# A change to a kernel

A Trainium2 kernel in raw Bass. Each change is traced through the code before it is run; then its result is given, and at the end why.

## The inputs

From the reference program:

~~~python
kernel_name = 'mk_seq_postln_d2_jaxref_r8_d6b08e'
~~~

The reference program's inputs, by name, type and shape:

~~~text
L0_attn_embedding: float32 [4, 1024, 128]
L0_attn_Wq: float32 [128, 128]
L0_attn_bq: float32 [128]
L0_attn_Wk: float32 [128, 128]
L0_attn_bk: float32 [128]
L0_attn_Wv: float32 [128, 128]
L0_attn_bv: float32 [128]
L0_attn_Wo: float32 [128, 128]
L0_attn_bo: float32 [128]
L0_ffn_wqkv: float32 [2, 128, 1536]
L0_ffn_q_scale: float32 [2, 64]
L0_ffn_k_scale: float32 [2, 64]
L0_ffn_wo: float32 [2, 512, 128]
L0_ffn_ln_g: float32 [2, 128]
L0_ffn_ln_b: float32 [2, 128]
L0_ffn_w1: float32 [2, 128, 682]
L0_ffn_b1: float32 [2, 682]
L0_ffn_w2: float32 [2, 341, 128]
L0_ffn_b2: float32 [2, 128]
L1_attn_ln_w: float32 [128]
L1_attn_ln_b: float32 [128]
L1_attn_w_q: float32 [128, 128]
L1_attn_w_kv: float32 [128, 256]
L1_attn_w_o: float32 [128, 128]
L1_attn_theta: float32 []
L1_ffn_w_gate: int32 [384, 128]
L1_ffn_w_up: int32 [384, 128]
L1_ffn_w_down: int32 [128, 384]
~~~

## The kernel

This version passes the check below. Parts that the changes do not touch are left out, as marked.

~~~python
from contextlib import ExitStack
import numpy as np
import concourse.bass as bass
from concourse import mybir
ACT = mybir.ActivationFunctionType
ALU = mybir.AluOpType
AX = mybir.AxisListType
F32 = mybir.dt.float32
BF16 = mybir.dt.bfloat16
I32 = mybir.dt.int32
P = 128
B = 4
S = 1024
# ... lines 14 to 16 left out
CH = 512
CT = CH // P
H = 16
HD = D // H
# ... lines 21 to 34 left out
QUADS = HD * (HD + 1) // 2
# ... lines 36 to 40 left out
class Step:
    def __init__(self, eng, sem, per, i, passed=None):
        self.eng, self.sem, self.per, self.i, self.n, self.passed = eng, sem, per, i, 0, passed
    def done(self, ins):
        self.n += 1
        ins.then_inc(self.sem, 1)
    def wait(self):
        self.eng.wait_ge(self.sem, self.per * self.i + self.n)
    def then_wait(self, ins):
        self.done(ins)
        self.wait()
# ... lines 52 to 55 left out
        self.nc, self.ctx, self.tag, self.handles = nc, ctx, tag, []
        self.signals = ctx if signals is None else signals
    def sb(self, name, shape, dt=F32):
        return self.ctx.enter_context(self.nc.sbuf_tensor(f"{self.tag}_{name}", shape, dt))
    def ps(self, name, shape, dt=F32):
        return self.ctx.enter_context(self.nc.psum_tensor(f"{self.tag}_{name}", shape, dt))
    def sem(self, name):
        handle = self.nc.alloc_semaphore(name=f"{self.tag}_{name}")
        if not self.handles:
            self.signals.callback(self.clear)
        self.handles.append(handle)
        return handle
    def clear(self):
        self.nc.all_engine_barrier()
        self.nc.clear_and_free_semaphores(self.handles)
        self.nc.all_engine_barrier()
    def sems(self, name, n=2):
        return [self.sem(f"{name}{k}") for k in range(n)]
class Landing:
    def __init__(self, s, name, per):
        self.sems, self.count = s.sems(name), 16 * per
    def all(self, eng):
        for sem in self.sems:
            eng.wait_ge(sem, self.count)
class Kept:
    LOADS = 8 + 2 * (5 + 14) + 5 + 3
    def __init__(self, nc, ctx, early):
        s = Scope(nc, ctx, "kept")
        self.nc = nc
        self.ident_in, self.arrived, self.ready = s.sem("ident_in"), s.sem("arrived"), s.sem("ready")
        self.ident = s.sb("ident", [P, P])
        self.wqkv = s.sb("wqkv", [P, 3 * D])
        self.wo = s.sb("wo", [P, D])
        self.gain, self.bias = s.sb("gain", [P, 1]), s.sb("bias", [P, 1])
        self.raw = s.sb("raw", [P, 3, 3 * P], I32)
        self.cast = s.sb("cast", [P, 3, 3 * P])
        self.angles_in, self.tables_ready, self.trig_ready, self.rope_ready = (
            s.sem(n) for n in ("angles_in", "tables_ready", "trig_ready", "rope_ready"))
        self.spread, self.rope_turned, self.rope_taken, self.mixer_ready = (
            s.sem(n) for n in ("spread", "rope_turned", "rope_taken", "mixer_ready"))
        self.mix_turned, self.mix_taken, self.dve_step, self.pool_step = (
            s.sem(n) for n in ("mix_turned", "mix_taken", "dve_step", "pool_step"))
        self.th = s.sb("th", [P, 8])
        self.pos = s.sb("pos", [P, S // P])
        self.basef = s.sb("basef", [P, HD // 2])
        self.hi16 = s.sb("hi16", [P, 1], BF16)
        self.ang = s.sb("ang", [P, 4, S // P, HD // 2])
        self.trig = s.sb("trig", [P, 2, S // P, HD // 2])
        self.rt = s.sb("rt", [P, 4, S // P, HD])
        self.rope = s.sb("rope", [P, 2, S])
# ... lines 106 to 112 stand in the diff
        self.token_rows = s.sb("token_rows", [P, TILES, D])
        self.mixer_in = {"N": s.sb("N", [P, 2, CT, D]), "HT": s.sb("HT", [P, 2, CH]), "mhalf": s.sb("mhalf", [P, CT]),
                         "stats": s.sb("stats", [P, CT, 6]), "mv": s.sb("mv", [P, 2, 2, CT, 2])}
        self.mixer_in.update({n: s.sb(n, [P, 2, 2, CT]) for n in ("veps", "rstd", "shift")})
        s = Scope(nc, early, "early")
        self.ident16 = s.sb("ident16", [P, P], BF16)
        self.mask32 = s.sb("mask32", [P, 2, 2, P])
        self.mask = s.sb("mask", [P, 2, 2, P], BF16)
        self.wo0 = s.sb("wo0", [P, D])
        self.bo0 = s.sb("bo0", [P, D])
        self.local = [{"wqkv": s.sb(f"wqkv{n}", [P, 3 * INNER]), "wo": s.sb(f"lwo{n}", [P, PAIRS, D]),
                       "scales": s.sb(f"scales{n}", [P, 2, WD]), "tab": s.sb(f"tab{n}", [P, 4, S // P, WD])} for n in range(2)]
        self.ffn = [{"wg": s.sb(f"wg{n}", [P, HIDDEN]), "wu": s.sb(f"wu{n}", [P, HIDDEN]), "wd": s.sb(f"wd{n}", [P, 3, D]),
                     "own": s.sb(f"own{n}", [P, 8]), "b2r": s.sb(f"b2r{n}", [P, D])} for n in range(2)]
        self.rows = s.sb("rows", [P, 2, S // P, H, HD])
    def load_ident(self, eng, a):
        eng.dma_start(self.ident[:, :], a["ident"]).then_inc(self.ident_in, 16)
    def load(self, eng, a, share):
        def bring(dst, src):
            eng.dma_start(dst, src).then_inc(self.arrived, 16)
        if share == 0:
            bring(self.wo0[:, :], a["L0_attn_Wo"])
            bring(self.bo0[:, :], row_of(a["L0_attn_bo"]))
            for g in range(2):
                rows = slice(WINDOW * g, WINDOW * g + WINDOW)
                bring(self.mask32[rows, :, 0, 0:WINDOW], a["mask"][0:WINDOW, 0:2, WINDOW:2 * WINDOW])
                bring(self.mask32[rows, :, 0, WINDOW:P], a["mask"][0:WINDOW, 0:2, 0:WINDOW])
                bring(self.mask32[rows, :, 1, :], a["mask"][WINDOW:P, 0:2, WINDOW:3 * WINDOW])
            for layer in range(2):
                k = self.local[layer]
                bring(k["wqkv"][:, :], a["L0_ffn_wqkv"][layer])
                bring(k["scales"][:, 0, :], row_of(a["L0_ffn_q_scale"][layer]))
                bring(k["scales"][:, 1, :], row_of(a["L0_ffn_k_scale"][layer]))
                bring(k["tab"][:, :, :, :], a["rotary"])
                bring(k["wo"][:, :, :], a["L0_ffn_wo"][layer].rearrange("(a p) d -> p a d", p=P))
        elif share < 3:
            layer = share - 1
            k, w1, b1, w2 = self.ffn[layer], a["L0_ffn_w1"][layer], a["L0_ffn_b1"][layer], a["L0_ffn_w2"][layer]
            bring(k["wg"][:, :], w1[:, HIDDEN:2 * HIDDEN])
            bring(k["wu"][:, :], w1[:, 0:HIDDEN])
            for t in range(3):
                m = min(P, HIDDEN - t * P)
                bring(k["wd"][0:m, t, :], w2[t * P:t * P + m, :])
                bring(k["own"][0:m, t:t + 1], column_of(b1[HIDDEN + t * P:HIDDEN + t * P + m]))
                bring(k["own"][0:m, 3 + t:4 + t], column_of(b1[t * P:t * P + m]))
            bring(k["own"][:, 6:7], column_of(a["L0_ffn_ln_g"][layer]))
            bring(k["own"][:, 7:8], column_of(a["L0_ffn_ln_b"][layer]))
            bring(k["b2r"][:, :], row_of(a["L0_ffn_b2"][layer]))
        else:
            bring(self.wqkv[:, 0:D], a["L1_attn_w_q"])
# ... lines 163 to 169 left out
    def prepare_tables(self, pool, layer):
        pool.wait_ge(self.arrived, 16 * self.LOADS)
        nc, half_d, k = self.nc, WD // 2, self.local[layer]
        for z in range(2):
# ... lines 174 to 176 left out
            for f in range(2):
                mine, other = slice(f * half_d, (f + 1) * half_d), slice((1 - f) * half_d, (2 - f) * half_d)
# ... lines 179 to 185 left out
    def angles(self, dve):
        nc, th, ang, basef, hi16 = self.nc, self.th, self.ang, self.basef, self.hi16
        nt, quarter = S // P, HD // 2
        dve.wait_ge(self.angles_in, 16 * 3)
        su = Step(dve, self.dve_step, 0, 0)
        DIV = 220.0
        q0, ql, rem, fr = th[:, 1:2], th[:, 2:3], th[:, 3:4], th[:, 4:5]
        su.then_wait(nc.vector.tensor_scalar(q0, th[:, 0:1], 1.0 / DIV, None, ALU.mult))
        su.then_wait(nc.vector.tensor_copy(hi16[:, :], q0))
        su.then_wait(nc.vector.tensor_tensor(ql, q0, hi16[:, :], ALU.subtract))
        su.then_wait(nc.vector.scalar_tensor_tensor(rem, hi16[:, :], -DIV, th[:, 0:1], ALU.mult, ALU.add))
        su.then_wait(nc.vector.scalar_tensor_tensor(rem, ql, -DIV, rem, ALU.mult, ALU.add))
        su.then_wait(nc.vector.scalar_tensor_tensor(fr, rem, 1.0 / DIV, q0, ALU.mult, ALU.add))
        su.then_wait(nc.vector.tensor_scalar(basef[:, :], basef[:, :], fr, None, ALU.mult))
        a = ang[:, 0]
        su.then_wait(nc.vector.tensor_tensor(a, self.pos[:, :].rearrange("p (t a) -> p t a", a=1).broadcast_to([P, nt, quarter]),
                                             basef[:, :].rearrange("p (a t) -> p a t", a=1).broadcast_to([P, nt, quarter]), ALU.mult))
        two_pi = 2 * np.pi
        c1 = 6.28125
        c2 = float(np.round((two_pi - c1) * 2 ** 19) / 2 ** 19)
        c3 = two_pi - c1 - c2
        magic = 1.5 * 2 ** 23
        k4096, k1 = ang[:, 2], ang[:, 1]
        def turns(kk, unit):
            su.then_wait(nc.vector.tensor_scalar(kk, a, float(1 / (two_pi * unit)), magic, ALU.mult, ALU.add))
            su.then_wait(nc.vector.tensor_scalar(kk, kk, magic, None, ALU.subtract))
        def take_off(kk, unit, parts):
            for part in parts:
                su.then_wait(nc.vector.scalar_tensor_tensor(a, kk, -part * unit, a, ALU.mult, ALU.add))
        for kk, unit in ((k4096, 4096.0), (k1, 1.0)):
            turns(kk, unit)
            take_off(kk, unit, (c1, c2))
        take_off(k1, 1.0, (c3,))
        take_off(k4096, 4096.0, (c3,))
        turns(k1, 1.0)
        take_off(k1, 1.0, (c1, c2, c3))
        pi = float(np.float32(np.pi))
        su.then_wait(nc.vector.tensor_scalar(ang[:, 2], a, pi, -pi, ALU.min, ALU.max))
        su.then_wait(nc.vector.tensor_scalar(ang[:, 3], a, float(np.pi / 2), None, ALU.add))
        su.then_wait(nc.vector.tensor_scalar(k1, ang[:, 3], pi, -two_pi, ALU.is_gt, ALU.mult))
        su.then_wait(nc.vector.tensor_tensor(ang[:, 3], ang[:, 3], k1, ALU.add))
        nc.vector.tensor_scalar(ang[:, 3], ang[:, 3], pi, -pi, ALU.min, ALU.max).then_inc(self.tables_ready, 1)
    def sines(self, act):
        nc, rt, trig = self.nc, self.rt, self.trig
        act.wait_ge(self.tables_ready, 1)
        nc.scalar.activation(trig[:, :, :, :], self.ang[:, 2:4], ACT.Sin).then_inc(self.trig_ready, 1)
        act.wait_ge(self.trig_ready, 1)
        for z, scale in ((0, float(HD) ** -0.5), (1, 1.0)):
            for e in range(2):
                nc.scalar.mul(rt[:, 2 * z, :, e:HD:2], trig[:, 1], scale).then_inc(self.rope_ready, 1)
                nc.scalar.mul(rt[:, 2 * z + 1, :, e:HD:2], trig[:, 0], scale if e else -scale).then_inc(self.rope_ready, 1)
    def spread_rows(self, pool):
        pool.wait_ge(self.rope_ready, 8)
        for z in range(2):
            one = self.rt[:, z].rearrange("p t (a d) -> p t a d", a=1)
            self.nc.gpsimd.tensor_copy(self.rows[:, z], one.broadcast_to([P, S // P, H, HD])).then_inc(self.spread, 1)
    def turn_rows(self, pe, z, half, bank):
        pe.wait_ge(self.ident_in, 16)
        pe.wait_ge(self.spread, 2)
        for t in range(CT):
            last = self.nc.tensor.transpose(bank[:, t * P:(t + 1) * P], self.rows[:, z, half * CT + t].rearrange("p h d -> p (h d)"),
                                            self.ident[:, :])
        last.then_inc(self.rope_turned, 1)
    def take_rows(self, act, n, z, half, bank):
        act.wait_ge(self.rope_turned, n + 1)
        self.nc.scalar.copy(self.rope[:, z, half * CH:(half + 1) * CH], bank).then_inc(self.rope_taken, 1)
    def build_forms(self, pool):
        nc, pick, forms, source, half = self.nc, self.pick, self.forms, self.source, self.half
        F = QUADS + HD + 1
# ... lines 255 to 268 stand in the diff
                                                e[:, r, 4:8].rearrange("p (a x) -> p a x", a=1).broadcast_to([P, 4, 4]), ALU.add))
                for z in range(2):
                    su.done(nc.gpsimd.tensor_tensor(u[:, r, 16 + 4 * z:20 + 4 * z].rearrange("p (x y) -> p x y", x=2),
                                                    e[:, r, 4 * z:4 * z + 2].rearrange("p (x a) -> p x a", a=1).broadcast_to([P, 2, 2]),
                                                    e[:, r, 4 * z + 2:4 * z + 4].rearrange("p (a x) -> p a x", a=1).broadcast_to([P, 2, 2]),
                                                    ALU.add))
            su.done(nc.gpsimd.tensor_tensor(u[:, :, 24:28], e[:, :, 0:HD:2], e[:, :, 1:HD:2], ALU.add))
            su.done(nc.gpsimd.tensor_copy(u[:, :, 28:36], e))
# ... lines 277 to 286 stand in the diff
        su.then_wait(nc.gpsimd.tensor_tensor(tmp, u, h.broadcast_to([P, 2, F]), ALU.mult))
        su.done(nc.gpsimd.tensor_tensor(w[:, :, 0:28], w[:, :, 0:28], tmp[:, :, 0:28], ALU.subtract))
        su.then_wait(nc.gpsimd.tensor_tensor(w[:, :, 36:44], w[:, :, 36:44], tmp[:, :, 36:44], ALU.subtract))
# ... lines 290 to 295 stand in the diff
        self.nc.tensor.transpose(bank, self.source[0:32, :], self.ident[0:32, 0:32]).then_inc(self.mix_turned, 1)
    def take_source(self, act, bank):
        act.wait_ge(self.mix_turned, 1)
        self.nc.scalar.copy(self.mixed[:, :], bank).then_inc(self.mix_taken, 1)
    def finish_mixer(self, pool):
        nc, mixed = self.nc, self.mixed
        F = QUADS + HD + 1
        pool.wait_ge(self.mix_taken, 1)
        m = self.mixer[:, 0:2 * F].rearrange("p (r f) -> p r f", r=2)
        nc.gpsimd.tensor_tensor(m[:, :, 28:36], m[:, :, 28:36], mixed[:, 0:16].rearrange("p (r f) -> p r f", r=2), ALU.add)\
            .then_inc(self.mixer_ready, 1)
        nc.gpsimd.tensor_tensor(m[:, :, 44:45], m[:, :, 44:45], mixed[:, 16:18].rearrange("p (r f) -> p r f", f=1), ALU.add)\
            .then_inc(self.mixer_ready, 1)
    def prepare_casts(self, pool):
        pool.wait_ge(self.ident_in, 16)
        nc = self.nc
        nc.gpsimd.tensor_copy(self.mask[:, :, :, :], self.mask32[:, :, :, :]).then_inc(self.ready, 1)
        nc.gpsimd.tensor_copy(self.ident16[:, :], self.ident[:, :]).then_inc(self.ready, 1)
        nc.gpsimd.tensor_copy(self.cast[:, :, :], self.raw[:, :, :]).then_inc(self.ready, 1)
        for e in range(2):
            nc.gpsimd.tensor_copy(self.wswap[:, e:D:2], self.wqkv[:, 1 - e:D:2]).then_inc(self.ready, 1)
        pool.wait_ge(self.ready, 17)
def row_of(vector):
    return vector.rearrange("(a n) -> a n", a=1).partition_broadcast(P)
def column_of(vector):
    return vector.rearrange("(n a) -> n a", a=1)
def pass_on(eng, passed):
    eng.sem_inc(passed, 1)
def norm_stats(nc, dve, st, stats, mv, veps, x):
    for t in range(CT):
        last = nc.vector.bn_stats(stats[:, t, :], x[:, t, :])
    st.then_wait(last)
    pass_on(dve, st.passed)
    for t in range(CT):
        last = nc.vector.bn_aggr(mv[:, t, :], stats[:, t, :])
    st.then_wait(last)
    return nc.vector.tensor_scalar(veps[:, :], mv[:, :, 1], EPS, None, ALU.add)
def phase_l0_project(nc, kept, a, x, wq, bq, wk, bk, wv, bv, ident_d, q_parts, k_parts, v_all, zero_rows, zeros_d, operands):
    with ExitStack() as ctx:
        s = Scope(nc, ctx, "pj")
        ident = s.sb("ident", [P, P])
        w = {n: s.sb("w" + n, [P, D]) for n in "qkv"}
        bias = {n: s.sb("b" + n, [P, 1]) for n in "qk"}
        bqs = s.sb("bqs", [P, 1])
        bvr = s.sb("bvr", [P, D])
        X = s.sb("X", [P, 2, CT, D])
        XT = s.sb("XT", [P, 2, CH])
        F = {n: s.sb("f" + n, [P, 2, CH]) for n in "qk"}
        R = s.sb("R", [P, CH])
        PT = {n: s.sb("pt" + n, [P, 2, 3, CH], BF16) for n in "qk"}
# ... lines 346 to 360 left out
        with nc.Block() as block:
# ... lines 362 to 411 left out
            def _(act):
# ... lines 413 to 418 left out
                with act.Fori(0, T // CH // 2) as i:
# ... lines 420 to 423 left out
                    for j in range(2):
                        for n, b, scale in (("q", bqs, SCALE), ("k", bias["k"], 1.0)):
# ... lines 426 to 428 left out
                            nc.scalar.activation(F[n][:, j, :], pM[n][j][:, :], ACT.Identity, bias=b[:, :], scale=scale)
# ... lines 430 to 432 left out
            def _(dve):
                dve.wait_ge(weights_in, 16 * 7)
                with dve.Fori(0, T // CH // 2) as i:
                    st = Step(dve, dve_step, 2 * 2 * 2, i)
                    for j in range(2):
                        for n in "qk":
# ... lines 439 to 441 left out
                            st.then_wait(nc.vector.tensor_tensor(R[:, :], F[n][:, j, :], parts[:, 0, :], ALU.subtract))
                            st.then_wait(nc.vector.tensor_copy(parts[:, 1, :], R[:, :]))
# ... lines 444 to 447 left out
                        nc.vector.tensor_tensor(out, pM["v"][j][:, :].rearrange("p (t d) -> p t d", t=CT),
                                                bvr[:, :].rearrange("p (t d) -> p t d", t=1).broadcast_to([P, CT, D]), ALU.add)\
# ... lines 450 to 461 left out
class ProjectTail:
# ... lines 463 to 465 left out
        self.nc, self.kept, self.attn, self.landing, self.following = nc, kept, attn, landing, following
        rows = lambda x: x.rearrange("b (j t p) d -> b j p t d", t=CT, p=P)
# ... lines 468 to 487 left out
    def gpsimd(self, pool):
# ... lines 489 to 492 left out
        for i, c in enumerate(self.ORDER):
            pool.wait_ge(self.x_in[i], 16)
            nc.gpsimd.tensor_tensor(self.chunks[:, c], self.chunks[:, c], bias, ALU.add).then_inc(self.biased, 1)
# ... lines 496 to 529 left out
    def add(self, dve, i):
# ... lines 531 to 533 left out
        self.nc.vector.tensor_tensor(x, self.pY[i % 4].rearrange("p (t d) -> p t d", t=CT), x, ALU.add).then_inc(self.added, 1)
# ... lines 535 to 568 left out
    def vector(self, dve):
        for i in range(len(self.ORDER)):
            self.add(dve, i)
# ... lines 572 to 574 left out
def phase_l0_heads(nc, s, kept, a, q_parts, k_parts, v_all, attn, operands, x_out_d, landing, following):
# ... lines 576 to 588 left out
    with s.ctx:
# ... lines 590 to 654 left out
        with nc.Block() as block:
# ... lines 656 to 751 left out
            def _(pe):
# ... lines 753 to 763 left out
                def cross(m, q, k):
                    r, i = divmod(ROW_ORDER[q], GB * QT)
                    b, t = divmod(i, QT)
                    rows = slice(GROUP_ROWS * r, GROUP_ROWS * r + BANDS)
# ... lines 768 to 778 left out
                def score_and_cross(n, g, k, m, row):
                    rows = slice(GROUP_ROWS * k, GROUP_ROWS * k + SCORE_K)
# ... lines 781 to 788 left out
                def products(n, g, half):
# ... lines 790 to 795 left out
                    cols = slice(half * HQ // 2, (half + 1) * HQ // 2)
# ... lines 797 to 947 left out
class LocalStart:
    def __init__(self, nc, s, kept, x_pad):
        self.nc, self.kept, self.x_pad = nc, kept, x_pad
# ... lines 951 to 954 left out
    def load(self, sp):
        for k in range(4):
            for half in range(2):
                cols = slice(half * D // 2, (half + 1) * D // 2)
# ... lines 959 to 971 left out
class FfnFeed:
# ... lines 973 to 991 left out
    def load_h(self, sp, n):
# ... lines 993 to 995 left out
        for half in range(2):
            cols = slice(half * D // 2, (half + 1) * D // 2)
# ... lines 998 to 1017 left out
    def end_stats(self, dve, n):
# ... lines 1019 to 1025 left out
        self.nc.vector.tensor_scalar(r["veps"][:, 0, u], r["mv"][:, 0, u, :, 1], EPS, None, ALU.add).then_inc(self.var_in, 1)
    def normalise(self, dve, n, tiles=slice(0, CT)):
# ... lines 1028 to 1034 left out
def phase_layers(nc, tensors, signals, kept, start, arrived, feed, pad, into_mixer):
# ... lines 1036 to 1047 left out
    SQ = s.sb("SQ", [P, 2, INNER])
# ... lines 1049 to 1087 left out
    down_made, down_taken, var_out, rstd_out, shift_out, done = (
        s.sem(n) for n in ("down_made", "down_taken", "var_out", "rstd_out", "shift_out", "done"))
# ... lines 1090 to 1121 left out
        before = [(m, j) for m in range(n, -1, -1) for j in range(KT - 1, -1, -1) if (m, j) < (n, k) and CHUNK[m].pair(j) == p]
# ... lines 1123 to 1134 left out
    with nc.Block() as block:
        @block.sync
        def _(sp):
            def rows_of(t):
                return pad["xa"] if t.layer == 0 else pad["l0"]
            def load_h(t):
                reach(sp, turned, t.k - RING + 1)
                b, i = t.row()
                for half in range(2):
                    cols = slice(half * D // 2, (half + 1) * D // 2)
# ... lines 1145 to 1212 left out
        def _(pe):
# ... lines 1214 to 1251 left out
            def score(t):
# ... lines 1253 to 1256 left out
                for w in range(2):
                    for r in range(2):
                        rows, queries = slice(WD * r, WD * r + WD), slice(WINDOW * w, WINDOW * w + WINDOW)
                        sees = mask[rows, min(t.kk % NT, 1), w:w + 1, :].broadcast_to([WD, PAIRS, P])
                        nc.tensor.matmul(pS[t.u][queries, r, :, :], ident16[rows, rows], sees, start=True, stop=False, skip_group_check=True)
                for p in range(PAIRS):
                    for w in range(2):
                        for r in range(2):
                            rows = slice(WD * r, WD * r + WD)
# ... lines 1266 to 1277 left out
            def weigh(t):
# ... lines 1279 to 1284 left out
                for p in range(PAIRS):
                    for w, values in ((0, VA), (1, V)):
                        for r in range(2):
                            cols = slice((2 * p + r) * WD, (2 * p + r + 1) * WD)
                            queries = slice(WINDOW * w, WINDOW * (w + 1))
# ... lines 1290 to 1393 left out
        def _(act):
# ... lines 1395 to 1436 left out
            def norm(n):
# ... lines 1438 to 1442 left out
                last.then_inc(done, 1)
# ... lines 1444 to 1499 left out
        def _(pool):
# ... lines 1501 to 1506 left out
            def add(t):
                pool.wait_ge(spun, 2 * (t.k + 1))
                nc.gpsimd.tensor_tensor(C[:, t.u, :, :], C[:, t.u, :, :], N[:, t.u, :, :], ALU.add).then_inc(added, 1)
# ... lines 1510 to 1518 left out
            def sum_x(n):
# ... lines 1520 to 1522 left out
                for a, term in enumerate(m.terms()):
                    nc.gpsimd.tensor_tensor(x, x, term, ALU.add).then_inc(x_summed, 1)
                    pool.wait_ge(x_summed, sums_before + a + 1)
            def power_out(n):
                m = CHUNK[n]
                pool.wait_ge(var_out, m.nn + 1)
                reach(pool, done, m.nn - 1)
                nc.gpsimd.tensor_tensor(rstd[:, m.u], veps[:, m.u], feed.room["mhalf"][:, :], ALU.pow).then_inc(rstd_out, 1)
            def step(layer, n):
                run(layer, n, (add, 2), (root, 2), (scale, 2))
# ... lines 1533 to 1558 left out
        def _(dve):
            def spin(t, z):
# ... lines 1561 to 1567 left out
                for f in range(2):
                    mine, other = slice(f * half_d, (f + 1) * half_d), slice((1 - f) * half_d, (2 - f) * half_d)
                    last = nc.vector.tensor_tensor(sin[:, :, mine], src[:, :, other], ts[:, :, mine].broadcast_to([P, WH, half_d]), ALU.mult)
                last.then_inc(spun, 1)
            def sum_squares(t):
                dve.wait_ge(squared, t.k + 1)
                reach(dve, clamped, t.k)
                nc.vector.tensor_reduce(sums[:, :, 0], SQ[:, :, :].rearrange("p z (h d) -> p (z h) d", h=WH), AX.X, ALU.add).then_inc(summed, 1)
# ... lines 1576 to 1593 left out
            def scale_e(t, r):
                dve.wait_ge(exped[r], t.k + 1)
                reach(dve, e_turned[r], t.k)
                sl = slice(PAIRS * r, PAIRS * (r + 1))
# ... lines 1598 to 1601 left out
            def add_x(t):
# ... lines 1603 to 1605 left out
                nc.vector.tensor_tensor(Y[:, t.u, :], pO[:, 0, :], X[:, t.u, :], ALU.add).then_inc(y_ready, 1)
            def feed_take(n):
# ... lines 1608 to 1610 left out
                nc.vector.tensor_scalar(feed.room["HT"][:, m.u, :], m.turned_in(), m.own[:, 2 * KT:2 * KT + 1], m.own[:, 2 * KT + 1:2 * KT + 2],
                                        ALU.mult, ALU.add).then_inc(feed.ht_ready, 1)
            def hidden(n, k):
# ... lines 1614 to 1616 left out
                nc.vector.scalar_tensor_tensor(U[k][0:rows, m.u, :], banks[m.pair(k)][1][0:rows, :], m.own[0:rows, KT + k:KT + k + 1],
                                               G[k][0:rows, :], ALU.add, ALU.mult).then_inc(hid_ready, 1)
            def add_rows(n):
# ... lines 1620 to 1622 left out
                if m.last:
                    reach(dve, done, m.nn - 1)
                dst = FY[:, m.u] if m.last else token_rows[:, m.nn]
                nc.vector.tensor_tensor(dst, pY.rearrange("p (t d) -> p t d", t=CT), feed.room["X0"][:, m.u], ALU.add).then_inc(down_taken, 1)
# ... lines 1627 to 1643 left out
            def attention(layer):
# ... lines 1645 to 1648 left out
                for n in range(0, TILES - 2):
# ... lines 1650 to 1655 left out
                    if 0 <= c < 2 and part > 2:
                        feed.normalise(dve, first + c, slice(2 * (part - 3), 2 * (part - 2)))
# ... lines 1658 to 1668 left out
            def forward(layer):
                first = layer * CHUNKS
                following = layer + 1 < LAYERS
                for n in range(first + 1, first + CHUNKS - 2):
# ... lines 1673 to 1680 left out
                    if not following:
                        into_mixer.vector(dve, n - first, done)
# ... lines 1683 to 1689 left out
                if not following:
                    into_mixer.vector(dve, CHUNKS - 2, done)
# ... lines 1692 to 1704 left out
                if not following:
                    into_mixer.vector(dve, CHUNKS - 1, done)
# ... lines 1707 to 1710 left out
                if not following:
                    into_mixer.vector(dve, CHUNKS, done)
# ... lines 1713 to 1717 left out
        self.nc, self.kept, self.hidden, self.KT = nc, kept, hidden, hidden // P
        self.weights = {"wg": s.sb("wg", [P, hidden]), "wu": s.sb("wu", [P, hidden]), "wd": s.sb("wd", [P, self.KT, D])}
        self.room = {"HT": s.sb("HT", [P, 2, CH])}
        self.rows = kept.token_rows[:, :, :].rearrange("p (c t) d -> p c t d", t=CT)
# ... lines 1722 to 1742 left out
def phase_ffn(nc, s, start, kept, weights, c, gate, hidden, ln, norm_out, by_act, x_out_d=None, arrived=None, landing=None, following=None):
# ... lines 1744 to 1746 left out
    with s.ctx:
# ... lines 1748 to 1765 left out
        y_made, y_taken, var_out, rstd_out, shift_out, done = (
            s.sem(n) for n in ("y_made", "y_taken", "var_out", "rstd_out", "shift_out", "done"))
        out_step, out_passed, x_summed, halves_set = (s.sem(n) for n in ("out_step", "out_passed", "x_summed", "halves_set"))
        stored = landing.sems if landing else None
        y_free = y_taken if norm_out else done
# ... lines 1771 to 1776 left out
        with nc.Block() as block:
# ... lines 1778 to 1783 left out
            def _(sp):
                def store(n):
                    sp.wait_ge(done, n + 1)
# ... lines 1787 to 1808 left out
            def _(pool):
                nc.gpsimd.memset(halves[:, :], -0.5).then_inc(halves_set, 1)
                pool.wait_ge(halves_set, 1)
                def step(n):
# ... lines 1813 to 1815 left out
                    if norm_out and live(n - 1):
                        pool.wait_ge(var_out, n)
                        reach(pool, done, n - 2)
                        nc.gpsimd.tensor_tensor(rstd[:, 1 - u], veps[:, 1 - u], halves[:, :], ALU.pow).then_inc(rstd_out, 1)
                    if ln and live(n):
                        pool.wait_ge(start.x_in[u], 16 * len(start.residuals) * (n // 2 + 1))
                        for a, term in enumerate(TERMS):
                            nc.gpsimd.tensor_tensor(residual(n), residual(n), term(u), ALU.add).then_inc(x_summed, 1)
# ... lines 1824 to 1863 left out
            def _(act):
# ... lines 1865 to 1870 left out
                def norm(n):
# ... lines 1872 to 1875 left out
                    last.then_inc(done, 1)
# ... lines 1877 to 1891 left out
            def _(dve):
                def step(n):
                    u, o, v = n % 2, n - 1, 1 - n % 2
                    def hidden_features(k):
# ... lines 1896 to 1898 left out
                        nc.vector.scalar_tensor_tensor(U[k][0:m, u, :], pU[k][0:m, :], own[0:m, KT + k:KT + k + 1] if ln else c,
                                                       G[k][0:m, :], ALU.add if ln else ALU.mult, ALU.mult).then_inc(hid_ready[k], 1)
# ... lines 1901 to 1911 left out
                    if live(o):
# ... lines 1913 to 1915 left out
                        reach(dve, done, o - 1)
                        y = pY[:, :].rearrange("p (t d) -> p t d", t=CT)
                        nc.vector.scalar_tensor_tensor(Y[:, v] if norm_out else token_rows[:, o], y, c, residual(o), ALU.mult, ALU.add)\
# ... lines 1919 to 1927 left out
                    if norm_out and live(o):
# ... lines 1929 to 1931 left out
                        else:
# ... lines 1933 to 1935 left out
                            last.then_inc(done, 1)
                for n in range(CHUNKS + 1):
                    step(n)
                    if following:
                        following.vector(dve, n, done)
class MixerStart:
    def __init__(self, nc, s, kept):
        self.nc, self.kept, self.room = nc, kept, kept.mixer_in
        self.rows = kept.token_rows[:, :, :].rearrange("p (c t) d -> p c t d", t=CT)
# ... lines 1945 to 1953 left out
            pool.wait_ge(self.h_normed, c - 1)
        pool.wait_ge(self.var_in, c + 1)
        self.nc.gpsimd.tensor_tensor(r["rstd"][:, 0, c % 2], r["veps"][:, 0, c % 2], r["mhalf"][:, :], ALU.pow).then_inc(self.rstd_in, 1)
    def take_stats(self, dve, c):
        r = self.room
        if c > 1:
            dve.wait_ge(self.rstd_in, c - 1)
            dve.wait_ge(self.shift_in, c - 1)
        st = Step(dve, self.in_step, 2, c, self.stats_passed)
        norm_stats(self.nc, dve, st, r["stats"], r["mv"][:, 0, c % 2], r["veps"][:, 0, c % 2], self.rows[:, c]).then_inc(self.var_in, 1)
    def shift_by(self, dve, c):
        r = self.room
        dve.wait_ge(self.rstd_in, c + 1)
        if c > 1:
            dve.wait_ge(self.h_normed, c - 1)
        self.nc.vector.scalar_tensor_tensor(r["shift"][:, 0, c % 2], r["mv"][:, 0, c % 2, :, 0], -1.0, r["rstd"][:, 0, c % 2], ALU.mult, ALU.mult)            .then_inc(self.shift_in, 1)
    def norm(self, act, c):
        r, u = self.room, c % 2
        if c > 1:
            act.wait_ge(self.turned, c - 1)
        act.wait_ge(self.shift_in, c + 1)
        for t in range(CT):
            last = self.nc.scalar.activation(r["N"][:, u, t, :], self.rows[:, c, t, :], ACT.Identity, bias=r["shift"][:, 0, u, t:t + 1],
                                             scale=r["rstd"][:, 0, u, t:t + 1])
        last.then_inc(self.h_normed, 1)
    def turn(self, pe, bank, c=0):
        pe.wait_ge(self.h_normed, c + 1)
        if c > 0:
            pe.wait_ge(self.ht_ready, c)
        for t in range(CT):
            last = self.nc.tensor.transpose(bank[:, t * P:(t + 1) * P], self.room["N"][:, c % 2, t, :], self.kept.ident[:, :])
        last.then_inc(self.turned, 1)
    def take(self, act, bank, c=0):
        act.wait_ge(self.turned, c + 1)
        self.nc.scalar.activation(self.room["HT"][:, c % 2, :], bank[:, :], ACT.Identity, bias=self.kept.bias[:, :], scale=self.kept.gain[:, :])            .then_inc(self.ht_ready, 1)
    def gpsimd(self, pool, n):
        if n in (5, 6):
            self.power(pool, n - 5)
    def vector(self, dve, n, rows_ready):
        if n in (6, 7):
            self.shift_by(dve, n - 6)
        if n in (5, 6):
            dve.wait_ge(rows_ready, n - 4)
            self.take_stats(dve, n - 5)
    def scalar(self, act, n):
        if n in (7, 8):
            self.norm(act, n - 7)
def phase_l1_attention(nc, s, kept, start, following):
    NT = S // P
    QUARTER = HD // 2
# ... lines 2004 to 2010 stand in the diff
        HT, mhalf, stats, mv, veps, rstd, shift = (room[n] for n in ("HT", "mhalf", "stats", "mv", "veps", "rstd", "shift"))
        CQ, SQ, QR = (s.sb(n, [P, 2, CH]) for n in ("CQ", "SQ", "QR"))
        CK, SK = (s.sb(n, [P, 2, CT, D]) for n in ("CK", "SK"))
        VA = s.sb("VA", [P, 2, NT, PH, VW])
        FK = s.sb("FK", [P, 2, NT, H, FORMS])
        FT = s.sb("FT", [P, 2, PH, CH])
        ZT = s.sb("ZT", [P, 2, P])
        ZC = s.sb("ZC", [P, 2 * P])
        Z2 = s.sb("Z2", [P, PH, VW])
        OT = s.sb("OT", [P, 2, CH])
        rec = s.sb("rec", [P, 2, CT, PH])
        A = s.sb("A", [P, 2, CT, D])
        AT = s.sb("AT", [P, 2, CH])
        Y = s.sb("Y", [P, 2, CT, D])
        pT = s.ps("pT", [P, CH])
        pM = [s.ps(f"pM{z}", [P, CH]) for z in range(2)]
        pK, pV = s.ps("pK", [P, CH]), s.ps("pV", [P, CH])
        pF = [s.ps(f"pF{z}", [P, CH]) for z in range(2)]
        pZ = s.ps("pZ", [P, CH])
        set_up = s.sem("set_up")
        ht_ready = start.ht_ready
        q_made, q_spun, q_ready, formed, ft_ready = (s.sem(n) for n in ("q_made", "q_spun", "q_ready", "formed", "ft_ready"))
        kv_made, v_taken, k_spun, k_added, fk_ready = (s.sem(n) for n in ("kv_made", "v_taken", "k_spun", "k_added", "fk_ready"))
        z_made, zt_ready, z_turned, zc_ready, z_mixed, z_ready = (
            s.sem(n) for n in ("z_made", "zt_ready", "z_turned", "zc_ready", "z_mixed", "z_ready"))
        o_made, o_turned, rec_ready, a_ready, a_turned, at_ready, y_made, y_taken = (
            s.sem(n) for n in ("o_made", "o_turned", "rec_ready", "a_ready", "a_turned", "at_ready", "y_made", "y_taken"))
        ot_ready = s.sems("ot_ready")
        var_out, rstd_out, shift_out, done = (s.sem(n) for n in ("var_out", "rstd_out", "shift_out", "done"))
        out_step, stats_passed = s.sem("out_step"), s.sem("out_passed")
        def reach(eng, sem, count):
            if count > 0:
                eng.wait_ge(sem, count)
        class Chunk:
            def __init__(self, b, j):
                self.b, self.j, self.c = b, j, 2 * b + j
                self.u, self.tiles = self.c % 2, slice(j * CT, (j + 1) * CT)
        def run(b, *ops):
            for op, j, offset, *rest in ops:
                if 0 <= b + offset < B:
                    op(Chunk(b + offset, j), *rest)
        with nc.Block() as block:
            @block.gpsimd
            def _(pool):
                nc.gpsimd.memset(ZT[:, :, :], 0.0).then_inc(set_up, 1)
                nc.gpsimd.memset(Z2[:, :, :], 0.0).then_inc(set_up, 1)
                nc.gpsimd.memset(VA[:, :, :, :, :], 0.0).then_inc(set_up, 1)
                nc.gpsimd.memset(FK[:, :, :, :, FORMS - 1:FORMS], 1.0).then_inc(set_up, 1)
                pool.wait_ge(set_up, 4)
                for u in range(2):
# ... lines 2061 to 2064 left out
                def power_out(m):
                    reach(pool, done, m.c - 1)
                    pool.wait_ge(var_out, m.c + 1)
                    nc.gpsimd.tensor_tensor(rstd[:, 1, m.u], veps[:, 1, m.u], mhalf[:, :], ALU.pow).then_inc(rstd_out, 1)
                def add_q(m):
                    pool.wait_ge(q_spun, m.c + 1)
                    reach(pool, formed, PH * (m.c - 1))
                    nc.gpsimd.tensor_tensor(QR[:, m.u], CQ[:, m.u], SQ[:, m.u], ALU.add).then_inc(q_ready, 1)
                def add_k(m):
                    pool.wait_ge(k_spun, m.c + 1)
                    reach(pool, z_made, 2 * (m.b - 1))
                    lin = FK[:, m.b % 2, m.tiles, :, QUADS:QUADS + HD].rearrange("p t h d -> p (t h) d")
                    nc.gpsimd.tensor_tensor(lin, CK[:, m.u].rearrange("p t (h d) -> p (t h) d", h=H),
                                            SK[:, m.u].rearrange("p t (h d) -> p (t h) d", h=H), ALU.add).then_inc(k_added, 1)
                def square_k(m):
                    pool.wait_ge(k_added, m.c + 1)
                    f = FK[:, m.b % 2, m.tiles, :, :].rearrange("p t h d -> p (t h) d")
                    n = CT * H
                    k = f[:, :, QUADS:QUADS + HD]
                    nc.gpsimd.tensor_tensor(f[:, :, 0:16].rearrange("p n (x y) -> p n x y", x=4),
                                            k[:, :, 0:4].rearrange("p n (x a) -> p n x a", a=1).broadcast_to([P, n, 4, 4]),
                                            k[:, :, 4:8].rearrange("p n (a x) -> p n a x", a=1).broadcast_to([P, n, 4, 4]), ALU.mult)
                    for z in range(2):
                        nc.gpsimd.tensor_tensor(f[:, :, 16 + 4 * z:20 + 4 * z].rearrange("p n (x y) -> p n x y", x=2),
                                                k[:, :, 4 * z:4 * z + 2].rearrange("p n (x a) -> p n x a", a=1).broadcast_to([P, n, 2, 2]),
                                                k[:, :, 4 * z + 2:4 * z + 4].rearrange("p n (a x) -> p n a x", a=1).broadcast_to([P, n, 2, 2]),
                                                ALU.mult)
                    nc.gpsimd.tensor_tensor(f[:, :, 24:28], k[:, :, 0:HD:2], k[:, :, 1:HD:2], ALU.mult)
                    nc.gpsimd.tensor_tensor(f[:, :, 28:36], k, k, ALU.mult).then_inc(fk_ready, 1)
                def step(b):
                    run(b, (power_in, 0, 2), (add_q, 0, 1), (add_k, 0, 1), (square_k, 0, 1), (add_q, 1, 1), (power_in, 1, 2), (add_k, 1, 1),
                        (square_k, 1, 1), (power_out, 0, 0), (power_out, 1, 0))
                for b in range(-1, B):
                    step(b)
            @block.tensor
            def _(pe):
                def turn_h(m):
                    reach(pe, y_taken, 2 * (m.b - 1))
                    if m.c > 0:
                        start.turn(pe, pT, m.c)
                def make_q(m):
                    pe.wait_ge(ht_ready, m.c + 1)
                    reach(pe, q_spun, m.c)
                    reach(pe, ot_ready[1], m.c - 2)
                    reach(pe, a_ready, 2 * (m.c - 2))
                    for z, w in enumerate((wqkv[:, 0:D], kept.wswap[:, :])):
                        last = nc.tensor.matmul(pM[z][:, :], w, HT[:, m.u, :], start=True, stop=True)
                    last.then_inc(q_made, 1)
                def make_kv(m):
                    pe.wait_ge(ht_ready, m.c + 1)
                    reach(pe, k_spun, m.c)
                    reach(pe, v_taken, m.c)
                    for z, bank in ((1, pK), (2, pV)):
                        for t in range(CT):
                            last = nc.tensor.matmul(bank[:, t * P:(t + 1) * P], HT[:, m.u, t * P:(t + 1) * P], wqkv[:, z * D:(z + 1) * D],
                                                    start=True, stop=True)
                    last.then_inc(kv_made, 1)
                def form(m, n):
                    if n == 0:
# ... lines 2124 to 2131 stand in the diff
                    pe.wait_ge(fk_ready, m.c + 1)
                    pe.wait_ge(v_taken, m.c + 1)
                    if m.j == 0:
                        reach(pe, z_ready, m.b)
                    for t in range(m.j * CT, (m.j + 1) * CT):
                        for g in range(2):
                            for c in range(4):
                                a = 4 * g + c
                                last = nc.tensor.matmul(pZ[VW * c:VW * c + VW, 2 * FORMS * g:2 * FORMS * (g + 1)], VA[:, m.b % 2, t, a, :],
                                                        FK[:, m.b % 2, t, 2 * a:2 * a + 2, :].rearrange("p h f -> p (h f)"),
                                                        start=(t == 0 and g == 0), stop=(t == NT - 1), skip_group_check=True)
                    last.then_inc(z_made, 1)
                def turn_z(m):
                    pe.wait_ge(zt_ready, m.b + 1)
                    for g in range(2):
                        last = nc.tensor.transpose(pZ[:, 2 * P + g * P:2 * P + (g + 1) * P], ZT[:, g, :], ident[:, :])
                    last.then_inc(z_turned, 1)
                def mix_z(m):
                    pe.wait_ge(zc_ready, m.b + 1)
                    nc.tensor.matmul(pZ[:, 0:2 * P], kept.mixer[:, :], ZC[:, :], start=True, stop=True).then_inc(z_mixed, 1)
                def read_out(m, g):
                    pe.wait_ge(ft_ready, PH * (m.c + 1))
                    pe.wait_ge(z_ready, m.b + 1)
                    if g == 0:
                        reach(pe, q_spun, min(m.c + 3, CHUNKS))
                        reach(pe, ot_ready[1], m.c)
                    else:
                        pe.wait_ge(ot_ready[0], m.c + 1)
                    for c in range(4):
                        last = nc.tensor.matmul(pM[0][VW * c:VW * c + VW, :], Z2[:, 4 * g + c, :], FT[:, m.u, 4 * g + c, :], start=True, stop=True)
                    last.then_inc(o_made, 1)
                def turn_out(m, g):
                    pe.wait_ge(ot_ready[g], m.c + 1)
                    reach(pe, a_ready, 2 * m.c + g)
                    for t in range(CT):
                        last = nc.tensor.transpose(pM[1][:, t * P:(t + 1) * P], OT[:, g, t * P:(t + 1) * P], ident[:, :])
                    last.then_inc(o_turned, 1)
                def turn_a(m):
                    pe.wait_ge(a_ready, 2 * (m.c + 1))
                    reach(pe, ht_ready, min(2 * m.b + 4, CHUNKS))
                    reach(pe, y_taken, m.c)
                    for t in range(CT):
                        last = nc.tensor.transpose(pT[:, t * P:(t + 1) * P], A[:, m.u, t, :], ident[:, :])
                    last.then_inc(a_turned, 1)
                def project(m):
                    pe.wait_ge(at_ready, m.c + 1)
                    for t in range(CT):
                        last = nc.tensor.matmul(pT[:, t * P:(t + 1) * P], AT[:, m.u, t * P:(t + 1) * P], wo[:, :], start=True, stop=True)
                    last.then_inc(y_made, 1)
                def step(b):
# ... lines 2182 to 2192 left out
                following.turn_weights(pe, (pF[0], pF[1], pK))
                pe.wait_ge(v_taken, CHUNKS)
                pe.wait_ge(done, 1)
                following.turn(pe, pV, ident)
            @block.scalar
            def _(act):
                def norm_in(m):
                    start.norm(act, m.c)
                def norm_out(m):
# ... lines 2202 to 2205 left out
                    last.then_inc(done, 1)
# ... lines 2207 to 2218 left out
                def take_form(m, n):
                    act.wait_ge(formed, PH * m.c + n + 1)
                    if n == 0:
                        reach(act, o_made, 2 * (m.c - 1))
                    nc.scalar.activation(FT[:, m.u, UP[n], :], pF[n % 2][:, :], ACT.Square, bias=kept.mixed[:, 20:21]).then_inc(ft_ready, 1)
# ... lines 2224 to 2249 left out
            def _(dve):
# ... lines 2251 to 2258 left out
                def spin_q(m):
                    dve.wait_ge(q_made, m.c + 1)
                    reach(dve, q_ready, m.c - 1)
                    cols = slice(m.j * CH, (m.j + 1) * CH)
                    nc.vector.tensor_tensor(CQ[:, m.u], pM[0][:, :], kept.rope[:, 0, cols], ALU.mult)
                    nc.vector.tensor_tensor(SQ[:, m.u], pM[1][:, :], kept.rope[:, 1, cols], ALU.mult).then_inc(q_spun, 1)
                def spin_k(m):
# ... lines 2266 to 2271 left out
                    nc.vector.tensor_tensor(CK[:, m.u].rearrange("p t (h d) -> p t h d", h=H), src, table(2, slice(0, HD), HD), ALU.mult)
                    for e in range(2):
                        last = nc.vector.tensor_tensor(sin[:, :, :, e:HD:2], src[:, :, :, 1 - e:HD:2], table(3, slice(e, HD, 2), QUARTER), ALU.mult)
# ... lines 2275 to 2295 left out
                def add_x(m):
                    dve.wait_ge(y_made, m.c + 1)
                    reach(dve, done, m.c - 1)
                    nc.vector.tensor_tensor(Y[:, m.u], pT[:, :].rearrange("p (t d) -> p t d", t=CT), X[:, m.c], ALU.add).then_inc(y_taken, 1)
                def shift_in_by(m):
                    start.shift_by(dve, m.c)
                def shift_out_by(m):
                    dve.wait_ge(rstd_out, m.c + 1)
                    reach(dve, done, m.c - 1)
# ... lines 2305 to 2313 left out
                following.take_weights(dve, (pF[0], pF[1], pK))
# ... lines 2315 to 2324 left out
        kept = Kept(nc, ctx, early)
# ... lines 2326 to 2402 left out
~~~

## The check

Each version is built for the chip and then run in the instruction-level simulator with its race detector on. The run must end, and the outputs must be finite and agree with the reference within bounds. A version can fail by a data race, a semaphore race, a deadlock, NaN or inf, wrong values, a read of memory that it has not written, or a refusal by the build. The simulator fills memory that was never written with NaN and refuses most reads of bytes that still belong to an earlier tile. The race detector takes semaphore waits and drains, with what follows from them, as order. Queue order serves between TensorE's matmuls and transposes, except in the row-tile case below; on another engine it does not order a compute instruction's write after an earlier compute instruction's read, whatever the distance. It also counts as data races, when nothing orders them, two engines on one PSUM bank and 32-partition quadrant, reads included; two matmuls from different row tiles of one tiling mode into one bank and quadrant; and two Pool instructions in which different Q7 cores both read or both write the same 16 partitions, the cores being counted from each operand's start partition. A wait on an engine's compute instruction covers its earlier compute instructions. Most reads of SBUF or PSUM bytes last written under another tensor's name are refused, padding included.

## Change 1, to the kernel above

~~~diff
--- before.py
+++ after.py
@@ -106,7 +106,7 @@
         self.wswap = s.sb("wswap", [P, D])
         self.half = s.sb("half", [P, 1])
         self.pick = s.sb("pick", [P, 2 * H])
-        self.forms = s.sb("forms", [P, 2, P])
+        self.forms = s.sb("forms", [P, 2, 2, P])
         self.source = s.sb("source", [P, P])
         self.mixed = s.sb("mixed", [P, 2 * H])
         self.mixer = s.sb("mixer", [P, P])
@@ -255,14 +255,14 @@
         pool.wait_ge(self.ident_in, 16)
         su = Step(pool, self.pool_step, 0, 0)
         su.done(nc.gpsimd.memset(half[:, :], 0.5))
-        su.done(nc.gpsimd.memset(forms[:, :, :], 0.0))
+        su.done(nc.gpsimd.memset(forms[:, :, :, :], 0.0))
         su.done(nc.gpsimd.memset(source[:, :], 0.0))
         su.then_wait(nc.gpsimd.tensor_tensor(pick[:, :], self.ident[:, 0:32], self.ident[:, 32:64], ALU.add))
         su.then_wait(nc.gpsimd.tensor_tensor(pick[:, :], pick[:, :], self.ident[:, 64:96], ALU.add))
         su.then_wait(nc.gpsimd.tensor_tensor(pick[:, :], pick[:, :], self.ident[:, 96:128], ALU.add))
         for par in range(2):
             e = pick[:, H * par:H * par + H].rearrange("p (r d) -> p r d", r=2)
-            u = forms[:, par, 0:2 * F].rearrange("p (r f) -> p r f", r=2)
+            u = forms[:, 0, par, 0:2 * F].rearrange("p (r f) -> p r f", r=2)
             for r in range(2):
                 su.done(nc.gpsimd.tensor_tensor(u[:, r, 0:16].rearrange("p (x y) -> p x y", x=4),
                                                 e[:, r, 0:4].rearrange("p (x a) -> p x a", a=1).broadcast_to([P, 4, 4]),
@@ -277,10 +277,11 @@
             su.done(nc.gpsimd.tensor_copy(u[:, :, 36:44], e))
         su.wait()
         w = source[:, 0:2 * F].rearrange("p (r f) -> p r f", r=2)
-        u = forms[:, 0, 0:2 * F].rearrange("p (r f) -> p r f", r=2)
+        u = forms[:, 0, 0, 0:2 * F].rearrange("p (r f) -> p r f", r=2)
         cut = [pick[:, k:k + 2].rearrange("p (r f) -> p r f", f=1) for k in (16, 18)]
         h = half[:, :].rearrange("p (r f) -> p r f", r=1)
         su.then_wait(nc.gpsimd.tensor_copy(w, cut[1].broadcast_to([P, 2, F])))
+        su.then_wait(nc.gpsimd.tensor_copy(forms[:, 1, :, :], forms[:, 0, :, :]))
         su.then_wait(nc.gpsimd.tensor_tensor(w[:, :, 36:45], w[:, :, 36:45],
                                              pick[:, 20:21].rearrange("p (r f) -> p r f", r=1).broadcast_to([P, 2, 9]), ALU.add))
         tmp = self.mixer[:, 0:2 * F].rearrange("p (r f) -> p r f", r=2)
@@ -290,6 +291,9 @@
         su.then_wait(nc.gpsimd.tensor_tensor(tmp[:, :, 0:1], cut[0], h.broadcast_to([P, 2, 1]), ALU.mult))
         su.done(nc.gpsimd.tensor_tensor(w[:, :, 36:44], w[:, :, 36:44], tmp[:, :, 0:1].broadcast_to([P, 2, HD]), ALU.subtract))
         su.then_wait(nc.gpsimd.tensor_tensor(w[:, :, 44:45], w[:, :, 44:45], tmp[:, :, 0:1], ALU.add))
+        for quarter in range(4):
+            rows = slice(32 * quarter, 32 * quarter + 32)
+            su.then_wait(nc.gpsimd.memset(forms[rows, 1 - quarter % 2, :, :], 0.0))
         nc.gpsimd.tensor_tensor(self.mixer[:, :], self.ident[:, :], half[:, :].broadcast_to([P, P]), ALU.mult).then_inc(self.mixer_ready, 1)
     def turn_source(self, pe, bank):
         pe.wait_ge(self.mixer_ready, 1)
@@ -2004,7 +2008,7 @@
     FORMS = QUADS + HD + 1
     PH = H // 2
     CHUNKS = 2 * B
-    UP = [0, 2, 4, 6, 1, 3, 5, 7]
+    UP = [0, 4, 2, 6, 1, 5, 3, 7]
     with s.ctx:
         ident, wqkv, wo = kept.ident, kept.wqkv, kept.wo
         X, room = start.rows, start.room
@@ -2124,8 +2128,8 @@
                         pe.wait_ge(q_ready, m.c + 1)
                     reach(pe, ft_ready, PH * m.c + n - 1)
                     quarter, par = UP[n] // 2, UP[n] % 2
-                    rows = slice(32 * quarter, 32 * quarter + 32)
-                    nc.tensor.matmul(pF[n % 2][:, :], kept.forms[rows, par, :], QR[rows, m.u, :], start=True, stop=True).then_inc(formed, 1)
+                    rows = slice(64 * (quarter // 2), 64 * (quarter // 2) + 64)
+                    nc.tensor.matmul(pF[n % 2][:, :], kept.forms[rows, quarter % 2, par, :], QR[rows, m.u, :], start=True, stop=True).then_inc(formed, 1)
                 def gather(m):
                     if m.c == 0:
                         pe.wait_ge(set_up, 6)
~~~

### Trace

1. The diff, hunk by hunk.
 - `forms` goes from `[P, 2, P]` to `[P, 2, 2, P]` fp32: 1024 to 2048 bytes per partition.
 - In `build_forms`, the zeroing memset covers four dims, and the per-parity `u` is `forms[:, 0, par, 0:2 * F]`.
 - The second `u` becomes `forms[:, 0, 0, 0:2 * F]`, and a Pool copy of `forms[:, 0]` into `forms[:, 1]` is added, counted on `pool_step`.
 - Four Pool memsets zero `forms[rows, 1 - quarter % 2, :, :]` on 32 partitions each, counted on `pool_step`.
 - `UP` becomes `[0, 4, 2, 6, 1, 5, 3, 7]`; it is the slot index of `FT` and the source of quarter and parity.
 - In `form`, the matmul takes 64 rows instead of 32, from `forms[rows, quarter % 2, par, :]` and `QR[rows, m.u, :]`, into `pF[n % 2]`.

2. Contents of variant 0. QUADS = 8*9/2 = 36, F = 45, so `u` covers columns 0 to 89 of 128. Column 44 of each r and columns 90 to 127 are written by the first memset, which now covers all four blocks. Each par writes its forms into variant 0, and `su.wait()` follows the last copy. Nothing in either variant is left unwritten, since variant 1 is memset and then copied over in full.

3. Does the added copy race with its neighbours? It comes after `su.then_wait(nc.gpsimd.tensor_copy(w, cut[1]...))`, so every earlier Pool write to `forms` has been waited for, the initial memset of variant 1 included. The copy carries `then_wait` itself, so the next instruction on Pool starts after it has completed. Source and destination are disjoint 1 KiB blocks, both `[P, 2, 128]`. Ordered on both sides.

4. Does the count on `pool_step` still hold? `Step(pool, self.pool_step, 0, 0)` has per = 0 and i = 0, so each wait is for `self.n`, which grows with each `done`. Five more increments shift later waits by themselves. If `prepare_tables` shared the semaphore, the base would be wrong. But `prepare_casts` adds 5 to `ready` and waits for 17, which leaves 12 for `prepare_tables`: 2 layers * 2 z * 3 instructions. So those instructions count on `ready`.

5. The four memsets, by hand:
 - quarter 0: partitions 0-31, variant 1.
 - quarter 1: partitions 32-63, variant 0.
 - quarter 2: partitions 64-95, variant 1.
 - quarter 3: partitions 96-127, variant 0.
 Variant 0 thus keeps its data on quarters 0 and 2, variant 1 on quarters 1 and 3. Is any of the erased data still wanted? `tmp` is made from `u` (variant 0, parity 0) by `tensor_tensor(tmp, u, ...)` with `then_wait`, several instructions earlier. After that `u` is not read in the printed lines; `finish_mixer` reads `mixer` and `mixed`.

6. Pool cores. Counted from the operand's start, a memset on partitions 32-63 runs on cores 0 and 1, while a full-height instruction writes them with cores 2 and 3. The Trainium skill's GPSIMD engine page warns that consecutive Pool instructions are no barrier between the cores. Here the instruction before the first memset is `su.then_wait(... w[:, :, 44:45] ...)`, each memset ends with `then_wait`, and the full-height write to `self.mixer` comes only after the last wait. The `su.done` on `w[:, :, 36:44]` is covered by the wait that follows it. No pair is left unordered. Starts of 0, 32, 64 and 96 with 32 partitions, in SBUF, are plain memset operands.

7. Does TensorE see the final `forms`? `form` waits at n = 0 for `q_ready >= m.c + 1`. That increment comes from `add_q` on Pool, in the attention phase, after `build_forms` on the same queue, whose last memset has been waited for by Pool itself. The wait covers the memsets.

8. The arithmetic of `form`.
 - n = 0: UP 0, quarter 0, par 0, rows 0-63, variant 0: quarter 1 is zero, so only quarter 0 counts.
 - n = 1: UP 4, quarter 2, rows 64-127, variant 0: quarter 3 is zero.
 - n = 2: UP 2, quarter 1, rows 0-63, variant 1: quarter 0 is zero.
 - n = 3: UP 6, quarter 3, rows 64-127, variant 1.
 - n = 7: UP 7, quarter 3, par 1, rows 64-127, variant 1.
 The added rows contribute 0 times a `QR` value. `QR[:, m.u]` is written over all 128 partitions by `add_q` from finite products, so no NaN enters. The result equals the 32-row product.

9. Does the reordered `UP` put results in the wrong slot? `take_form` writes `FT[:, m.u, UP[n], :]` with the same n, so slot a still holds pair a. `UP` is a permutation of 0 to 7. `read_out` waits for `ft_ready >= PH * (m.c + 1)`, all eight, before reading any slot. The order within the chunk is not seen.

10. Row tiles and banks. Even n now always uses rows 0-63 and `pF[0]`; odd n uses rows 64-127 and `pF[1]`. Two row tiles therefore never meet in one bank among these matmuls. Formerly n = 0 and n = 2 were different row tiles in one bank. Reuse is held by `reach(pe, ft_ready, PH * m.c + n - 1)`: at m.c = 3, n = 4, it asks for 27, that is takes 0 to 2 of the chunk, so the take of n = 2 from `pF[0]` is done. At n = 0 of chunk 3 it asks for 23, which covers the take of n = 6 in chunk 2. The ScalarE read and the next TensorE write do not overlap.

11. Could the `formed` count mislead? Matmuls n and n + 1 lie in different row tiles and both increment it, as two 32-row tiles did. The Trainium skill's TensorE page states that MATMULs start and complete in program order, so count n + 1 means matmul n has landed. `add_q` overwrites `QR` after `formed >= PH * (m.c - 1)`, all eight readers of chunk c - 2, wider row reads included.

12. Operand legality. Both operands start at partition 0 or 64 and span 64; the output is 512 fp32 columns on 128 partitions, one bank. The stationary slice is 128 contiguous columns. Legal for a 64-row tile.

13. Space. Growth is 1024 bytes per partition for a tensor held in `Kept`. Peak use includes left-out allocations, so the total cannot be formed. This remains the one open point.

14. Weighing. No fault was found on the printed lines. The riskiest new accesses are the quarter-height Pool memsets over bytes that other cores wrote; `su.then_wait` on each, with the wait just before them, closes that. The zero halves match `quarter % 2`. A pass is expected, the residual risk being space that is not visible.

Verdict before the run: it passes the check (chance of passing: 90 in 100).

### Result

The version passed the check. It also gave the right result on a Trainium2 chip.

## Why change 1 passed

A near version failed with a data race:

~~~text
RaceCondition: Serialization hazard (Pool instruction with Q7 core 2 writing SBUF partitions 32-47 then Pool instruction with Q7 core 0 writing SBUF partitions 32-47): the earlier instruction is Pool instruction #62 and engine Pool is only synchronized with Pool instructions through #60 when the current instruction issues; two Q7 cores both reading, or both writing, the same 16 SBUF partitions at the same time can corrupt data and hang the Pool engine (seen on trn2 hardware). Make the Pool engine wait for the earlier instruction's completion before it issues the current one.
Earlier instruction:
[cut]
~~~

From that version to this one:

~~~diff
--- before.py
+++ after.py
@@ -291,9 +291,8 @@
         su.then_wait(nc.gpsimd.tensor_tensor(tmp[:, :, 0:1], cut[0], h.broadcast_to([P, 2, 1]), ALU.mult))
         su.done(nc.gpsimd.tensor_tensor(w[:, :, 36:44], w[:, :, 36:44], tmp[:, :, 0:1].broadcast_to([P, 2, HD]), ALU.subtract))
-        su.done(nc.gpsimd.tensor_tensor(w[:, :, 44:45], w[:, :, 44:45], tmp[:, :, 0:1], ALU.add))
+        su.then_wait(nc.gpsimd.tensor_tensor(w[:, :, 44:45], w[:, :, 44:45], tmp[:, :, 0:1], ALU.add))
         for quarter in range(4):
             rows = slice(32 * quarter, 32 * quarter + 32)
-            su.done(nc.gpsimd.memset(forms[rows, 1 - quarter % 2, :, :], 0.0))
-        su.wait()
+            su.then_wait(nc.gpsimd.memset(forms[rows, 1 - quarter % 2, :, :], 0.0))
         nc.gpsimd.tensor_tensor(self.mixer[:, :], self.ident[:, :], half[:, :].broadcast_to([P, P]), ALU.mult).then_inc(self.mixer_ready, 1)
     def turn_source(self, pe, bank):
~~~

The place most likely to break is the run of four Pool memsets on `forms[rows, 1 - quarter % 2, :, :]`. Each covers 32 partitions from its own start, and in a Pool instruction the Q7 cores count from the operand's start partition. So the memset on partitions 32-63 writes 32-47 with core 0, while a full-height Pool instruction writes them with core 2. Program order on Pool does not hold the cores against each other.

Two lines keep it right: `su.then_wait(nc.gpsimd.tensor_tensor(w[:, :, 44:45], ...))` just before the loop, and `su.then_wait(nc.gpsimd.memset(...))` inside it. Every full-height write has completed before a memset issues, each memset before the next, and the last before the full-height write of `self.mixer`.

The near version had `su.done` in both places and one `su.wait()` after the loop. Its message names core 2 writing partitions 32-47 in instruction #62, then core 0 writing the same partitions, with Pool synchronized only through #60. #62 is likely the `w[:, :, 44:45]` add and the later one likely the quarter 1 memset; the cut message does not print them. The rule comes from the message and the check's text; the GPSIMD page adds that consecutive Pool instructions are no barrier between cores.

The trace in hindsight. The forecast was right. Step 6 decided it: it counts cores from the operand's start, sees cores 0 and 1 on partitions 32-63 against cores 2 and 3 of a full-height write, and closes this with the waits before and inside the loop. Recounted and found to agree: 45 forms per r and 90 columns, the memset quarters and variants, the `UP` order, the waits for 27 and 23, and 12 plus 5 making 17 on `ready`. Step 4 inferred the instructions of `prepare_tables`, which are left out, from that count. Step 13 left space open because allocations are not printed; the pass settles that it fits. The right result on the chip agrees with steps 8 and 9.

To carry over. When Pool instructions on part of the partitions are added beside full-height ones, count the Q7 cores from each operand's start partition, and check for a completion wait or an explicit drain between any two in which different cores both read or both write the same 16 partitions, the full-height ones before the first and after the last included.
